# A change to a kernel

A Trainium2 kernel in Tile for eight cores. Each change is traced through the code before it is run; then its result is given, and at the end why.

## The inputs

From the reference program:

~~~python
kernel_name = 'mk_adaln_d1_jaxref_r8_62244c'
~~~

The reference program's inputs, by name, type and shape, before any split over the cores:

~~~text
L0_attn_x: bfloat16 [32, 256, 128]
L0_attn_Wq: bfloat16 [128, 1024]
L0_attn_Wkv: bfloat16 [128, 2048]
L0_attn_Wo: bfloat16 [1024, 128]
L0_attn_bo: bfloat16 [128]
L0_ffn_w_gate: bfloat16 [352, 128]
L0_ffn_w_up: bfloat16 [352, 128]
L0_ffn_w_down: bfloat16 [128, 352]
L0_c: bfloat16 [32, 128]
L0_wmod: bfloat16 [128, 768]
~~~

## The kernel

This version passes the check below. Lines that stand in the diff are not repeated here, as marked.

~~~python
from contextlib import ExitStack
from concourse import mybir
import concourse.bass as bass
AF = mybir.ActivationFunctionType
ALU = mybir.AluOpType
AX = mybir.AxisListType
BF = mybir.dt.bfloat16
F16 = mybir.dt.float16
F32 = mybir.dt.float32
U16 = mybir.dt.uint16
U32 = mybir.dt.uint32
NB = 4
H = 16
I = 352
NBLK = I // 16
SHARD = ("core_a", "core_b", "hbm")
def input_shard_spec():
    return {
        "L0_attn_x": (SHARD, None, None),
        "L0_c": (SHARD, None),
    }
def bc(ap, axis, n):
    u = ap.unsqueeze(axis)
    shape = list(u.shape)
    shape[axis] = n
    return u.to_broadcast(shape)
def quant32(nc, pool, src, out, nblk, te, tag):
    v = src.rearrange("p (b j) -> p b j", j=16)
    sc = pool.tile([128, nblk], F32, name=tag + "sc")
    nsc = pool.tile([128, nblk], F32, name=tag + "nsc")
    inv = pool.tile([128, nblk], F32, name=tag + "inv")
    xn = pool.tile([128, nblk, 16], F32, name=tag + "xn")
    T = pool.tile([128, nblk, 16], F32, name=tag + "T")
    y = pool.tile([128, nblk, 16], F32, name=tag + "y")
    nc.vector.tensor_reduce(sc[:], v, AX.X, ALU.max, apply_absolute_value=True)
    nc.vector.tensor_scalar(sc[:], sc[:], 1.0 / 6.0, 1e-12, ALU.mult, ALU.max)
    nc.vector.tensor_scalar(nsc[:], sc[:], 1.0 + 2.0 ** -21, None, ALU.mult)
    nc.vector.reciprocal(inv[:], nsc[:])
    yield
    te.tensor_tensor(xn[:], v, bc(inv[:], 2, 16), ALU.mult)
    nc.vector.tensor_scalar(T[:].bitcast(U32), xn[:].bitcast(U32), 0x7F800000, 0x00400000,
                            ALU.bitwise_and, ALU.bitwise_or)
    nc.vector.tensor_scalar(T[:], T[:], 1.5, float(2 ** 22), ALU.max, ALU.mult)
    yield
    te.tensor_tensor(y[:], T[:], xn[:], ALU.add)
    te.tensor_tensor(y[:], y[:], T[:], ALU.subtract)
    yield
    te.tensor_tensor(out, y[:], bc(sc[:], 2, 16), ALU.mult)
    yield
def kernel(tc, ins, outs):
    nc = tc.nc
    x_d, wq_d, wkv_d, wo_d, bo_d = (ins["L0_attn_" + n] for n in ("x", "Wq", "Wkv", "Wo", "bo"))
    wg_d, wu_d, wd_d = (ins["L0_ffn_w_" + n] for n in ("gate", "up", "down"))
    c_d, wmod_d = ins["L0_c"], ins["L0_wmod"]
    out = outs[0]
# ... lines 56 to 83 stand in the diff
            nc.sync.dma_start(out=wgu[0:96, 3 * i + 2, :], in_=w[256:352, :])
        wdn = cst.tile([128, I], BF, name="wdn")
        nc.sync.dma_start(out=wdn[:], in_=wd_d[:, :])
        wo = cst.tile([128, 8, 128], BF, name="wo")
# ... lines 88 to 130 stand in the diff
            nc.gpsimd.tensor_scalar(ab[:], ab[:], 0.25, None, ALU.max)
            nc.gpsimd.tensor_tensor(gv, ab[:], sg[:], ALU.mult)
            nc.gpsimd.tensor_scalar(mc[:, 5, :], mc[:, 5, :], 0.5, None, ALU.mult)
            yield
            pt = psM.tile([16, 128], F32, name="mm")
            nc.tensor.transpose(pt[:], mc[:, 2:6, :].rearrange("p k b -> p (k b)"), id32[:])
            mT = cst.tile([16, 128], F32, name="mT")
# ... lines 138 to 143 stand in the diff
        def prep_ffn_weights():
            wguq = cst.tile([128, 6, 128], F16, name="wguq")
            nc.gpsimd.memset(wgu[96:128, 2, :], 0.0)
# ... lines 147 to 154 stand in the diff
                    n = 128 if c < 2 else 96
                    nc.tensor.transpose(pw[:, c, 0:n], wguq[0:n, 3 * t + c, :], id16[0:n, 0:n])
                o = wT[:, t, :].rearrange("p (j b) -> p b j", j=16)
# ... lines 158 to 188 stand in the diff
                                 bias=mc[:, 0, b:b + 1])
# ... lines 190 to 406 stand in the diff
                    try:
# ... lines 408 to 457 stand in the diff
~~~

## The check

Each version is built for the chip and then run in the instruction-level simulator with its race detector on. The run must end, and the outputs must be finite and agree with the reference within bounds. A version can fail by a data race, a semaphore race, a deadlock, NaN or inf, wrong values, a read of memory that it has not written, or a refusal by the build. The simulator fills memory that was never written with NaN and refuses most reads of bytes that still belong to an earlier tile. Tile gives a tile its slot at its first write; tiles of one tag take their slots in the order in which the code first writes them, while other ready work may be reordered; a deadlock over slots is found when the kernel is built.

## Change 1, to the kernel above

~~~diff
--- before.py
+++ after.py
@@ -56,28 +56,30 @@
     mod_d = nc.dram_tensor("mod_scratch", [16 * 128], F32, kind="Internal")
     with ExitStack() as st:
         cst = st.enter_context(tc.sbuf_pool(name="cst", bufs=1))
-        wrk = st.enter_context(tc.sbuf_pool(name="wrk", bufs=2))
+        wrk = st.enter_context(tc.sbuf_pool(name="wrk", bufs=3))
         att = st.enter_context(tc.sbuf_pool(name="att", bufs=2))
-        ptp = st.enter_context(tc.sbuf_pool(name="ptp", bufs=4))
-        psT = st.enter_context(tc.psum_pool(name="psT", bufs=2))
+        ptp = st.enter_context(tc.sbuf_pool(name="ptp", bufs=5))
+        psT = st.enter_context(tc.psum_pool(name="psT", bufs=3))
         psO = st.enter_context(tc.psum_pool(name="psO", bufs=1))
-        psQ = st.enter_context(tc.psum_pool(name="psQ", bufs=1))
-        psM = st.enter_context(tc.psum_pool(name="psM", bufs=2))
-        xs = [cst.tile([128, 2, 128], BF, name="x%d" % b) for b in range(NB)]
+        psQ = st.enter_context(tc.psum_pool(name="psQ", bufs=2))
+        psM = st.enter_context(tc.psum_pool(name="psM", bufs=1))
+        xall = cst.tile([128, NB, 2, 128], BF, name="xall")
+        xs = [xall[:, b] for b in range(NB)]
         xv = x_d[:, :, :].rearrange("b (q p) d -> b p q d", p=128)
-        nc.sync.dma_start(out=xs[0][:], in_=xv[0])
+        nc.sync.dma_start(out=xs[0], in_=xv[0])
         cT = cst.tile([128, NB], BF, name="cT")
         with nc.allow_non_contiguous_dma(reason="tiny"):
             nc.scalar.dma_start(out=cT[:], in_=c_d[:, :].rearrange("b d -> d b"))
         wmod = cst.tile([128, 768], BF, name="wmod")
-        nc.sync.dma_start(out=wmod[:], in_=wmod_d[:, :])
+        nc.scalar.dma_start(out=wmod[:, 0:256], in_=wmod_d[:, 0:256])
         wq = cst.tile([128, 1024], BF, name="wq")
-        nc.scalar.dma_start(out=wq[:], in_=wq_d[:, :])
         wkv = cst.tile([128, 2048], BF, name="wkv")
+        nc.sync.dma_start(out=wq[:], in_=wq_d[:, :])
         nc.sync.dma_start(out=wkv[:, 0:1024], in_=wkv_d[:, 0:1024])
         nc.sync.dma_start(out=wkv[:, 1024:2048], in_=wkv_d[:, 1024:2048])
+        nc.sync.dma_start(out=wmod[:, 256:768], in_=wmod_d[:, 256:768])
         for b in range(1, NB):
-            nc.sync.dma_start(out=xs[b][:], in_=xv[b])
+            nc.sync.dma_start(out=xs[b], in_=xv[b])
         wgu = cst.tile([128, 6, 128], BF, name="wgu")
         for i, w in enumerate((wg_d, wu_d)):
             nc.sync.dma_start(out=wgu[:, 3 * i:3 * i + 2, :], in_=w[0:256, :].rearrange("(c p) d -> p c d", p=128))
@@ -88,43 +90,59 @@
         nc.sync.dma_start(out=wo[:], in_=wo_d[:, :].rearrange("(c p) d -> p c d", p=128))
         bo = cst.tile([1, 128], BF, name="bo")
         nc.sync.dma_start(out=bo[:], in_=bo_d[:].unsqueeze(0))
+        junk = cst.tile([128, 512], BF, name="junk")
+        nc.vector.memset(junk[:], 0.0)
         id16 = cst.tile([128, 128], F16, name="id16")
         id32 = cst.tile([128, 128], F32, name="id32")
-        for t in (id16, id32):
+        idbf = cst.tile([128, 128], BF, name="idbf")
+        for t in (id16, id32, idbf):
             nc.gpsimd.memset(t[:], 1.0)
             nc.gpsimd.affine_select(t[:], t[:], pattern=[[-1, 128]], compare_op=ALU.is_equal, fill=0.0, base=0,
                                     channel_multiplier=1)
-        ones = cst.tile([1, 128], BF, name="ones")
+        ones = cst.tile([128, 128], BF, name="ones")
         nc.gpsimd.memset(ones[:], 1.0)
-        mhalf = cst.tile([128, 2], F32, name="mhalf")
+        one16 = cst.tile([1, 128], F16, name="one16")
+        nc.gpsimd.memset(one16[:], 1.0)
+        mhalf = cst.tile([128, 2 * NB], F32, name="mhalf")
         nc.gpsimd.memset(mhalf[:], -0.5)
-        junk = cst.tile([128, 512], BF, name="junk")
-        nc.vector.memset(junk[:], 0.0)
+        Vs = [cst.tile([128, 2, H, 65], F16, name="V%d" % i) for i in range(2)]
+        hqs = [cst.tile([128, 2, 384], F16, name="hq%d" % i) for i in range(2)]
+        for i in range(2):
+            nc.gpsimd.memset(Vs[i][:, :, :, 64:65], 1.0)
+            nc.gpsimd.memset(hqs[i][:, :, I:384], 0.0)
         pj = psQ.tile([128, 512], F32, name="qk")
-        for i in range(20):
+        for i in range(8):
             nc.tensor.matmul(pj[:], junk[:, 0:128], junk[:], start=True, stop=True)
         th = cst.tile([128, NB], F32, name="th")
         nc.scalar.activation(th[:], cT[:], AF.Tanh, scale=0.5)
         sl = cst.tile([128, NB], F32, name="sl")
-        nc.vector.scalar_tensor_tensor(sl[:], th[:], 1.0, cT[:], ALU.add, ALU.mult)
-        nc.vector.tensor_scalar(sl[:], sl[:], 0.5, None, ALU.mult)
         parts = cst.tile([128, 3, NB], BF, name="parts")
-        for i in range(3):
-            nc.vector.tensor_copy(parts[:, i, :], sl[:])
-            if i < 2:
-                nc.vector.tensor_tensor(sl[:], sl[:], parts[:, i, :], ALU.subtract)
-        pm = psM.tile([128, 6, NB], F32, name="mm")
-        for c in range(6):
+        mc = cst.tile([128, 6, NB], F32, name="mc")
+        def mod_first():
+            nc.vector.tensor_scalar(th[:], th[:], 1.0, 0.5, ALU.add, ALU.mult)
+            nc.vector.tensor_tensor(sl[:], th[:], cT[:], ALU.mult)
             for i in range(3):
-                nc.tensor.matmul(pm[:, c, :], wmod[:, 128 * c:128 * c + 128], parts[:, i, :], start=i == 0, stop=i == 2)
-        mc = cst.tile([128, 6, NB], F32, name="mc")
-        nc.vector.tensor_copy(mc[:], pm[:])
-        nc.vector.tensor_scalar(mc[:, 1:5:3, :], mc[:, 1:5:3, :], 1.0, None, ALU.add)
+                nc.vector.tensor_copy(parts[:, i, :], sl[:])
+                if i < 2:
+                    nc.vector.tensor_tensor(sl[:], sl[:], parts[:, i, :], ALU.subtract)
+            mod_mm(0, 2)
+            nc.vector.tensor_scalar(mc[:, 1, :], mc[:, 1, :], 1.0, None, ALU.add)
+        def mod_mm(c0, c1):
+            pm = psM.tile([128, c1 - c0, NB], F32, name="mm")
+            for c in range(c0, c1):
+                for i in range(3):
+                    nc.tensor.matmul(pm[:, c - c0, :], wmod[:, 128 * c:128 * c + 128], parts[:, i, :], start=i == 0,
+                                     stop=i == 2)
+            nc.vector.tensor_copy(mc[:, c0:c1, :], pm[:])
         modb = cst.tile([128, 4, NB, 128], F32, name="modb")
-        def mod_broadcast():
+        mod16 = cst.tile([128, 2, NB, 128], F16, name="mod16")
+        def mod_rest():
+            mod_mm(2, 6)
+            yield
             gv = mc[:, 2:6:3, :]
             sg = wrk.tile([128, 2, NB], F32, name="sg")
             ab = wrk.tile([128, 2, NB], F32, name="ab")
+            nc.gpsimd.tensor_scalar(mc[:, 4, :], mc[:, 4, :], 1.0, None, ALU.add)
             nc.gpsimd.tensor_scalar(sg[:], gv, 0.0, 2.0, ALU.is_ge, ALU.mult)
             nc.gpsimd.tensor_scalar(sg[:], sg[:], 1.0, None, ALU.subtract)
             nc.gpsimd.tensor_tensor(ab[:], gv, sg[:], ALU.mult)
@@ -138,6 +156,8 @@
             nc.vector.tensor_copy(mT[:], pt[:])
             nc.sync.dma_start(out=mod_d[:].rearrange("(r d) -> r d", r=16), in_=mT[:])
             nc.sync.dma_start(out=modb[:].rearrange("p k b d -> p (k b d)"), in_=mod_d[:].partition_broadcast(128))
+            yield
+            nc.gpsimd.tensor_copy(mod16[:], modb[:, 0:4:3])
             yield
         wT = cst.tile([128, 2, I], F16, name="wT")
         wdT = cst.tile([128, 3, 128], F16, name="wdT")
@@ -147,8 +167,9 @@
             nc.gpsimd.memset(wgu[96:128, 5, :], 0.0)
             yield from quant32(nc, cst, wgu[:].rearrange("p c d -> p (c d)"),
                                wguq[:].rearrange("p c (b j) -> p (c b) j", j=16), 48, nc.gpsimd, "qg")
-            wdq = cst.tile([128, 16, NBLK], F16, name="wdq")
-            yield from quant32(nc, cst, wdn[:], wdq[:].rearrange("p j b -> p b j"), NBLK, nc.gpsimd, "qd")
+            wdq = cst.tile([128, 384], F16, name="wdq")
+            nc.gpsimd.memset(wdq[:, I:384], 0.0)
+            yield from quant32(nc, cst, wdn[:], wdq[:, 0:I].rearrange("p (j b) -> p b j", j=16), NBLK, nc.gpsimd, "qd")
             for t in range(2):
                 pw = psM.tile([128, 3, 128], F16, name="mm")
                 for c in range(3):
@@ -158,31 +179,36 @@
                 nc.scalar.copy(o, pw[:].rearrange("p c d -> p (c d)")[:, 0:I].rearrange("p (b j) -> p b j", j=16))
                 yield
             pw = psM.tile([128, 3, 128], F16, name="mm")
-            wf = wdq[:].rearrange("p j b -> p (j b)")
             for c in range(3):
-                n = 128 if c < 2 else 96
-                nc.tensor.transpose(pw[0:n, c, :], wf[:, 128 * c:128 * c + n], id16[:])
-            nc.scalar.copy(wdT[:, 0:2, :], pw[:, 0:2, :])
-            nc.scalar.copy(wdT[0:96, 2, :], pw[0:96, 2, :])
-            yield
-        def ln_stats(src, tag):
-            mv = wrk.tile([128, 2, 2], F32, name=tag + "mv")
-            for t in range(2):
+                nc.tensor.transpose(pw[:, c, :], wdq[:, 128 * c:128 * c + 128], id16[:])
+            nc.scalar.copy(wdT[:], pw[:])
+            yield
+        def stats(src, T, mv, tag):
+            for t in range(T):
                 s6 = wrk.tile([128, 6], F32, name=tag + "s6")
                 nc.vector.bn_stats(s6[:], src[:, t, :])
                 nc.vector.bn_aggr(mv[:, t, :], s6[:])
-            rs = wrk.tile([128, 2], F32, name=tag + "rs")
-            nc.vector.tensor_scalar(rs[:], mv[:, :, 1], 1e-5, None, ALU.add)
-            nc.gpsimd.tensor_tensor(rs[:], rs[:], mhalf[:], ALU.pow)
-            return mv, rs
+        def rstd(rs, var, n):
+            nc.vector.tensor_scalar(rs, var, 1e-5, None, ALU.add)
+            nc.gpsimd.tensor_tensor(rs, rs, mhalf[:, 0:n], ALU.pow)
+        mv1 = cst.tile([128, 2 * NB, 2], F32, name="mv1")
+        rs1 = cst.tile([128, 2 * NB], F32, name="rs1")
+        def ln1(b0, b1):
+            for b in range(b0, b1):
+                stats(xs[b], 2, mv1[:, 2 * b:2 * b + 2, :], "l1")
+            rstd(rs1[:, 2 * b0:2 * b1], mv1[:, 2 * b0:2 * b1, 1], 2 * (b1 - b0))
         QT, KT, V = {}, {}, {}
+        def ecopy(e, out, in_):
+            if e == "a":
+                nc.scalar.copy(out, in_)
+            else:
+                nc.vector.tensor_copy(out, in_)
         def qkv(b):
-            mv, rs = ln_stats(xs[b], "l1")
             hh = wrk.tile([128, 2, 128], F16, name="hh")
             ph = psQ.tile([128, 2, 128], F16, name="qk")
             for t in range(2):
-                nc.vector.tensor_scalar(hh[:, t, :], xs[b][:, t, :], mv[:, t, 0:1], rs[:, t:t + 1],
-                                        ALU.subtract, ALU.mult)
+                nc.vector.tensor_scalar(hh[:, t, :], xs[b][:, t, :], mv1[:, 2 * b + t, 0:1],
+                                        rs1[:, 2 * b + t:2 * b + t + 1], ALU.subtract, ALU.mult)
                 nc.tensor.transpose(ph[:, t, :], hh[:, t, :], id16[:])
             hT = att.tile([128, 256], F16, name="hT")
             nc.scalar.activation(hT[:], ph[:].rearrange("p t q -> p (t q)"), AF.Identity, scale=mc[:, 1, b:b + 1],
@@ -190,217 +216,254 @@
             yield
             QT[b] = att.tile([128, 8, 256], F16, name="QT")
             KT[b] = att.tile([128, 8, 256], F16, name="KT")
-            V[b] = att.tile([128, 2, H, 65], F16, name="V")
-            nc.gpsimd.memset(V[b][:, :, :, 64:65], 1.0)
-            for c in range(0, 8, 2):
-                for dst, w in ((QT[b], wq), (KT[b], wkv)):
+            V[b] = Vs[b % 2]
+            def qk(c):
+                for dst, w, e in ((QT[b], wq, "a"), (KT[b], wkv, "v")):
                     pq = psQ.tile([128, 2, 256], F32, name="qk")
                     for k in range(2):
                         nc.tensor.matmul(pq[:, k, :], w[:, 128 * (c + k):128 * (c + k) + 128], hT[:], start=True, stop=True)
-                    if w is wq:
-                        nc.scalar.copy(dst[:, c:c + 2, :], pq[:])
-                    else:
-                        nc.vector.tensor_copy(dst[:, c:c + 2, :], pq[:])
+                    ecopy(e, dst[:, c:c + 2, :], pq[:])
                     yield
-            for hf in range(2):
+            def vv(hf):
                 for t in range(2):
                     pv = psQ.tile([128, 512], F32, name="qk")
                     nc.tensor.matmul(pv[:], hT[:, 128 * t:128 * t + 128], wkv[:, 1024 + 512 * hf:1536 + 512 * hf],
                                      start=True, stop=True)
-                    vo, vi = V[b][:, t, 8 * hf:8 * hf + 8, 0:64], pv[:].rearrange("p (h d) -> p h d", d=64)
-                    if t:
-                        nc.scalar.copy(vo, vi)
-                    else:
-                        nc.vector.tensor_copy(vo, vi)
+                    ecopy("va"[t], V[b][:, t, 8 * hf:8 * hf + 8, 0:64], pv[:].rearrange("p (h d) -> p h d", d=64))
                     yield
-        PT, gms, gmT = {}, {}, {}
-        G = cst.tile([128, 8 * NB], F32, name="G")
-        rcs = cst.tile([128, 2 * NB, 2, 8], F32, name="rcs")
+            yield from qk(0)
+            yield from vv(0)
+            yield from qk(2)
+            yield from vv(1)
+            yield from qk(4)
+            yield from qk(6)
+        PT, PD, gms, gmT, ex = {}, {}, {}, {}, {}
+        POS = psO.tile([128, 2, 512], F32, name="pos")
+        chk = cst.tile([128, NB, 4, 2, 4], F32, name="chk")
+        rcs = cst.tile([128, NB, 4, 2, 4], F32, name="rcs")
         def s_max(n):
             b, p = divmod(n, 8)
             g, j = divmod(n, 4)
             if j == 0:
                 gms[g] = att.tile([128, 2, 128], BF, name="gm")
                 nc.gpsimd.memset(gms[g][:], 0.0)
-            S = psT.tile([128, 2, 2, 256], F32, name="ST")
+            S = [psT.tile([128, 2, 256], F32, name="ST") for _ in range(2)]
             for t in range(2):
                 for a in range(2):
                     r = slice(64 * a, 64 * a + 64)
-                    nc.tensor.matmul(S[:, a, t, :], QT[b][r, p, 128 * t:128 * t + 128], KT[b][r, p, :],
+                    nc.tensor.matmul(S[a][:, t, :], QT[b][r, p, 128 * t:128 * t + 128], KT[b][r, p, :],
                                      start=True, stop=True)
             for a in range(2):
-                nc.vector.tensor_reduce(gms[g][:, :, 64 * a + j], S[:, a], AX.X, ALU.max)
+                nc.vector.tensor_reduce(gms[g][:, :, 64 * a + j], S[a][:], AX.X, ALU.max)
             if j == 3:
-                pg = psO.tile([128, 2, 128], BF, name="po")
+                pg = psM.tile([128, 2, 128], BF, name="mm")
                 for t in range(2):
-                    nc.tensor.transpose(pg[:, t, :], gms[g][:, t, :], ex["idbf"][:])
+                    nc.tensor.transpose(pg[:, t, :], gms[g][:, t, :], idbf[:])
                 gmT[g] = att.tile([128, 256], BF, name="gmT")
                 nc.vector.tensor_copy(gmT[g][:], pg[:].rearrange("p t q -> p (t q)"))
-        def scores(n, exact=False):
-            b, p = divmod(n, 8)
-            g, j = divmod(n, 4)
-            ST = psT.tile([128, 2, 512], F32, name="ST")
-            PT[n] = ptp.tile([128, 2, 512], BF, name="PT")
+        def diag(pt, ps, i0, i1):
+            v = pt[:].rearrange("p a (c q) -> p a c q", c=4)[:, :, i0:i1 + 1:i1 - i0, :]
+            nc.gpsimd.affine_select(ps[:], v, pattern=[[0, 2], [0, 2], [1, 128]], compare_op=ALU.is_ge, fill=0.0,
+                                    base=0, channel_multiplier=-1)
+        def scores(b, p, exact=False):
+            g, j = divmod(8 * b + p, 4)
+            ST = [psT.tile([128, 512], F32, name="ST") for _ in range(2)]
+            pt = ptp.tile([128, 2, 512], BF, name="PT")
+            pd = ptp.tile([128, 2, 2, 128], BF, name="PD")
             for k in range(2):
                 for a in range(2):
                     r = slice(64 * a, 64 * a + 64)
-                    nc.tensor.matmul(ST[:, a, 256 * k:256 * k + 256], KT[b][r, p, 128 * k:128 * k + 128],
+                    nc.tensor.matmul(ST[a][:, 256 * k:256 * k + 256], KT[b][r, p, 128 * k:128 * k + 128],
                                      QT[b][r, p, :], start=True, stop=not exact)
-                for a in range(2):
-                    r = slice(64 * a, 64 * a + 64)
-                    if exact:
-                        nc.tensor.matmul(ST[:, a, 256 * k:256 * k + 256], ex["sel"][r, j, :], gmT[g][r, :],
+                if exact:
+                    for a in range(2):
+                        r = slice(64 * a, 64 * a + 64)
+                        nc.tensor.matmul(ST[a][:, 256 * k:256 * k + 256], ex["sel"][r, j, :], gmT[g][r, :],
                                          start=False, stop=True)
-            nc.scalar.activation(PT[n][:], ST[:], AF.Exp, scale=0.125, accum_out=G[:, n:n + 1])
-            dv = PT[n][:].rearrange("p a (c q) -> p a c q", c=4)[:, :, 0:4:3, :]
-            nc.gpsimd.affine_select(dv, dv, pattern=[[0, 2], [0, 2], [1, 128]], compare_op=ALU.is_ge, fill=0.0,
-                                    base=0, channel_multiplier=-1)
-        pos, on = {}, {}
-        def pv(n):
-            b, p = divmod(n, 8)
-            g, j = divmod(n, 4)
-            if j == 0:
-                pos[g] = att.tile([128, 2, 4, 130], F32, name="pos")
-            if p == 0:
-                on[b] = att.tile([128, 2, 1024], F16, name="on")
-            po = psO.tile([128, 2, 2, 65], F32, name="po")
             for a in range(2):
-                h = 2 * p + a
-                nc.tensor.matmul(po[:, 0, a, :], PT[n][:, a, 0:128], V[b][:, 0, h, :], start=True, stop=True)
-                nc.tensor.matmul(po[:, 1, a, :], PT[n][:, a, 128:256], V[b][:, 0, h, :], start=True, stop=False)
-                nc.tensor.matmul(po[:, 1, a, :], PT[n][:, a, 384:512], V[b][:, 1, h, :], start=False, stop=True)
-            nc.scalar.copy(pos[g][:, :, j, :], po[:].rearrange("p t a d -> p t (a d)"))
-            if j == 3:
-                pg = pos[g][:].rearrange("p t j (a d) -> p t (j a) d", a=2)
-                rc = rcs[:, g]
-                nc.vector.tensor_scalar(rc, pg[:, :, :, 64], 1e-8, None, ALU.add)
-                nc.vector.reciprocal(rc, rc)
+                nc.scalar.activation(pt[:, a, :], ST[a][:], AF.Exp, scale=0.125)
+            diag(pt, pd, 0, 3)
+            for a in range(2):
                 for t in range(2):
-                    nc.gpsimd.tensor_tensor(
-                        on[b][:, t, 512 * (g % 2):512 * (g % 2) + 512].rearrange("p (h d) -> p h d", d=64),
-                        pg[:, t, :, 0:64], bc(rc[:, t, :], 2, 64), ALU.mult)
-        res = [cst.tile([128, 2, 128], BF, name="res%d" % b) for b in range(NB)]
-        every = [cst.tile([128, 8, 256], BF, name="every%d" % b) for b in range(NB)]
-        def post(b):
-            pw = psM.tile([128, 2, 128], F32, name="mm")
-            for t in range(2):
-                pt = psM.tile([128, 8, 128], F16, name="mm")
+                    for k in range(2):
+                        i = 128 * (2 * k + t)
+                        PT[b, p, a, k, t] = pt[:, a, i:i + 128]
+                    PD[b, p, a, t] = pd[:, a, t, :]
+        def scores_half(b, p, t):
+            ST = [psT.tile([128, 512], F32, name="ST") for _ in range(2)]
+            pt = ptp.tile([128, 2, 512], BF, name="PT")
+            pd = ptp.tile([128, 2, 2, 128], BF, name="PD")
+            for e in range(2):
+                for k in range(2):
+                    for a in range(2):
+                        r = slice(64 * a, 64 * a + 64)
+                        i = 256 * e + 128 * k
+                        nc.tensor.matmul(ST[a][:, i:i + 128], KT[b][r, p + e, 128 * k:128 * k + 128],
+                                         QT[b][r, p + e, 128 * t:128 * t + 128], start=True, stop=True)
+            for a in range(2):
+                nc.scalar.activation(pt[:, a, :], ST[a][:], AF.Exp, scale=0.125)
+            diag(pt, pd, t, 2 + t)
+            for a in range(2):
+                for e in range(2):
+                    for k in range(2):
+                        i = 256 * e + 128 * k
+                        PT[b, p + e, a, k, t] = pt[:, a, i:i + 128]
+                    PD[b, p + e, a, t] = pd[:, a, e, :]
+        on = [cst.tile([128, 2, 1024], F16, name="on%d" % b) for b in range(NB)]
+        def pv(b, p, ts):
+            for a in range(2):
+                h, j = 2 * p + a, 2 * (p % 2) + a
+                v0, v1 = V[b][:, 0, h, :], V[b][:, 1, h, :]
+                for t in ts:
+                    o, f = POS[:, t, 65 * j:65 * j + 65], POS[:, t, 260 + j:261 + j]
+                    if t == 0:
+                        nc.tensor.matmul(o, PD[b, p, a, 0], v0, start=True, stop=True)
+                    else:
+                        nc.tensor.matmul(o, PT[b, p, a, 0, 1], v0, start=True, stop=False)
+                        nc.tensor.matmul(o, PD[b, p, a, 1], v1, start=False, stop=True)
+                    for k in range(2):
+                        nc.tensor.matmul(f, PT[b, p, a, k, t], ones[:, 0:1], start=k == 0, stop=k == 1)
+        def norm(b, u, ts):
+            w = slice(ts[0], ts[-1] + 1)
+            rc = rcs[:, b, u, w, :]
+            nc.vector.tensor_scalar(rc, POS[:, w, 64:260:65], 1e-8, None, ALU.add)
+            nc.vector.reciprocal(rc, rc)
+            nc.vector.tensor_tensor(on[b][:, w, 256 * u:256 * u + 256].rearrange("p t (h d) -> p t h d", d=64),
+                                    POS[:, w, 0:260].rearrange("p t (h d) -> p t h d", d=65)[:, :, :, 0:64],
+                                    bc(rc, 3, 64), ALU.mult)
+            nc.vector.scalar_tensor_tensor(chk[:, b, u, w, :], POS[:, w, 260:264], 1.0, rc, ALU.add, ALU.mult)
+        PIECES = [(b, (0, 1)) for b in range(NB - 1)] + [(NB - 1, (0,)), (NB - 1, (1,))]
+        res = [cst.tile([128, len(ts), 128], BF, name="res%d" % i) for i, (b, ts) in enumerate(PIECES)]
+        every = [cst.tile([128, 8, 128 * len(ts)], BF, name="every%d" % i) for i, (b, ts) in enumerate(PIECES)]
+        wob, bog, wdb = {}, {}, {}
+        def scale_weights(b):
+            wob[b] = cst.tile([128, 8, 128], F16, name="wob%d" % b)
+            nc.vector.tensor_tensor(wob[b][:], wo[:], bc(mod16[:, 0, b, :], 1, 8), ALU.mult)
+            bog[b] = cst.tile([1, 128], F16, name="bog%d" % b)
+            nc.gpsimd.tensor_tensor(bog[b][:], bo[:], mod16[0:1, 0, b, :], ALU.mult)
+            wdb[b] = cst.tile([128, 3, 128], F16, name="wdb%d" % b)
+            nc.gpsimd.tensor_tensor(wdb[b][:], wdT[:], bc(mod16[:, 1, b, :], 1, 3), ALU.mult)
+            yield
+        def post(i, tail=False):
+            b, ts = PIECES[i]
+            T, w = len(ts), slice(ts[0], ts[-1] + 1)
+            te = nc.vector if tail else nc.gpsimd
+            def mm(shape, dt):
+                pool, tag = ((psM, "mm"), (psM, "mm"), (psM, "mm"), (psQ, "qk"), (psT, "ST"))[i]
+                return pool.tile(shape, dt, name=tag)
+            x1 = wrk.tile([128, T, 128], F32, name="x1")
+            for t in ts:
+                pt = mm([128, 8, 128], F16)
                 for c in range(8):
                     nc.tensor.transpose(pt[:, c, :], on[b][:, t, 128 * c:128 * c + 128], id16[:])
                 oT = wrk.tile([128, 8, 128], F16, name="oT")
                 nc.vector.tensor_copy(oT[:], pt[:])
+                pw = POS[:, 1, 264:392]
                 for c in range(8):
-                    nc.tensor.matmul(pw[:, t, :], oT[:, c, :], wo[:, c, :], start=c == 0, stop=False)
-                nc.tensor.matmul(pw[:, t, :], ones[:], bo[:], start=False, stop=True)
+                    nc.tensor.matmul(pw, oT[:, c, :], wob[b][:, c, :], start=c == 0, stop=False)
+                nc.tensor.matmul(pw, one16[:], bog[b][:], start=False, stop=False)
+                nc.tensor.matmul(pw, idbf[:], xs[b][:, t, :], start=False, stop=True)
+                nc.scalar.copy(x1[:, t - ts[0], :], pw)
                 yield
-            x1 = wrk.tile([128, 2, 128], F32, name="x1")
-            nc.vector.tensor_tensor(x1[:], pw[:], bc(modb[:, 0, b, :], 1, 2), ALU.mult)
-            nc.gpsimd.tensor_tensor(x1[:], x1[:], xs[b][:], ALU.add)
-            yield
-            mv, rs = ln_stats(x1, "l2")
-            h2 = wrk.tile([128, 2, 128], F32, name="h2")
-            for t in range(2):
+            mv = wrk.tile([128, T, 2], F32, name="mv2")
+            rs = wrk.tile([128, T], F32, name="rs2")
+            stats(x1, T, mv, "l2")
+            rstd(rs[:], mv[:, :, 1], T)
+            yield
+            h2 = wrk.tile([128, T, 128], F32, name="h2")
+            for t in range(T):
                 nc.vector.tensor_scalar(h2[:, t, :], x1[:, t, :], mv[:, t, 0:1], rs[:, t:t + 1], ALU.subtract, ALU.mult)
-            nc.gpsimd.tensor_tensor(h2[:], h2[:], bc(modb[:, 2, b, :], 1, 2), ALU.mult)
-            nc.gpsimd.tensor_tensor(h2[:], h2[:], bc(modb[:, 1, b, :], 1, 2), ALU.add)
-            yield
-            h2q = wrk.tile([128, 2, 128], F16, name="h2q")
+            te.tensor_tensor(h2[:], h2[:], bc(modb[:, 2, b, :], 1, T), ALU.mult)
+            te.tensor_tensor(h2[:], h2[:], bc(modb[:, 1, b, :], 1, T), ALU.add)
+            yield
+            h2q = wrk.tile([128, T, 128], F16, name="h2q")
             yield from quant32(nc, wrk, h2[:].rearrange("p t d -> p (t d)"),
-                               h2q[:].rearrange("p t (b j) -> p (t b) j", j=16), 16, nc.gpsimd, "q2")
-            ph = psM.tile([128, 2, 128], F16, name="mm")
-            for t in range(2):
+                               h2q[:].rearrange("p t (b j) -> p (t b) j", j=16), 8 * T, te, "q2")
+            ph = mm([128, T, 128], F16)
+            for t in range(T):
                 nc.tensor.transpose(ph[:, t, :], h2q[:, t, :], id16[:])
-            h2T = wrk.tile([128, 2, 128], F16, name="h2T")
+            h2T = wrk.tile([128, T, 128], F16, name="h2T")
             nc.scalar.copy(h2T[:], ph[:])
             yield
-            h3 = wrk.tile([128, 2, I], F32, name="h3")
-            for t in range(2):
-                pg = psM.tile([128, I], F32, name="mm")
-                pu = psM.tile([128, I], F32, name="mm")
-                nc.tensor.matmul(pg[:], h2T[:, t, :], wT[:, 0, :], start=True, stop=True)
-                nc.tensor.matmul(pu[:], h2T[:, t, :], wT[:, 1, :], start=True, stop=True)
-                tg = wrk.tile([128, I], F32, name="tg")
-                nc.scalar.activation(tg[:], pg[:], AF.Tanh, scale=0.5)
-                nc.vector.scalar_tensor_tensor(tg[:], tg[:], 1.0, pg[:], ALU.add, ALU.mult)
-                nc.vector.tensor_tensor(h3[:, t, :], tg[:], pu[:], ALU.mult)
-                yield
-            sc = wrk.tile([128, 2, NBLK], F32, name="q3sc")
-            inv = wrk.tile([128, 2, NBLK], F32, name="q3inv")
+            h3 = wrk.tile([128, T, I], F32, name="h3")
+            for t in range(T):
+                for f in (0, 176):
+                    gu = mm([128, 2, 176], F32)
+                    for k in range(2):
+                        nc.tensor.matmul(gu[:, k, :], h2T[:, t, :], wT[:, k, f:f + 176], start=True, stop=True)
+                    tg = wrk.tile([128, 176], F32, name="tg")
+                    nc.scalar.activation(tg[:], gu[:, 0, :], AF.Tanh, scale=0.5)
+                    nc.vector.scalar_tensor_tensor(tg[:], tg[:], 1.0, gu[:, 0, :], ALU.add, ALU.mult)
+                    nc.vector.tensor_tensor(h3[:, t, f:f + 176], tg[:], gu[:, 1, :], ALU.mult)
+                    yield
+            sc = wrk.tile([128, T, NBLK], F32, name="q3sc")
+            inv = wrk.tile([128, T, NBLK], F32, name="q3inv")
             hv = h3[:].rearrange("p t (j b) -> p t j b", j=16)
-            sc16 = wrk.tile([128, 2, NBLK], F16, name="q3sh")
+            sc16 = wrk.tile([128, T, NBLK], F16, name="q3sh")
             nc.vector.tensor_reduce(sc[:], h3[:].rearrange("p t (j b) -> p t b j", j=16), AX.X, ALU.max,
                                     apply_absolute_value=True)
             nc.vector.tensor_scalar(sc[:], sc[:], 1.0 / 6.0, 2e-12, ALU.mult, ALU.max)
             nc.vector.reciprocal(inv[:], sc[:])
             nc.vector.tensor_copy(sc16[:], sc[:])
             yield
-            xn = wrk.tile([128, 2, 16, NBLK], F16, name="q3xn")
-            T = wrk.tile([128, 2, 16, NBLK], F16, name="q3T")
-            hq = wrk.tile([128, 2, 16, NBLK], F16, name="q3hq")
-            nc.gpsimd.tensor_tensor(xn[:], hv, bc(inv[:], 2, 16), ALU.mult)
-            yield
-            nc.vector.tensor_scalar(T[:].bitcast(U16), xn[:].bitcast(U16), 0x7C00, 0x0200,
+            xn = wrk.tile([128, T, 16, NBLK], F16, name="q3xn")
+            Tm = wrk.tile([128, T, 16, NBLK], F16, name="q3T")
+            hq = hqs[i % 2]
+            te.tensor_tensor(xn[:], hv, bc(inv[:], 2, 16), ALU.mult)
+            yield
+            nc.vector.tensor_scalar(Tm[:].bitcast(U16), xn[:].bitcast(U16), 0x7C00, 0x0200,
                                     ALU.bitwise_and, ALU.bitwise_or)
-            nc.vector.tensor_scalar(T[:], T[:], 1.5, 512.0, ALU.max, ALU.mult)
-            nc.vector.tensor_tensor(xn[:], T[:], xn[:], ALU.add)
-            nc.vector.tensor_tensor(xn[:], xn[:], T[:], ALU.subtract)
-            nc.vector.tensor_tensor(hq[:], xn[:], bc(sc16[:], 2, 16), ALU.mult)
-            yield
-            py = psM.tile([128, 2, 128], F32, name="mm")
-            for t in range(2):
-                pt = psM.tile([128, 3, 128], F16, name="mm")
-                hf = hq[:, t].rearrange("p j b -> p (j b)")
-                hT = wrk.tile([128, 3, 128], F16, name="h3T")
+            nc.vector.tensor_scalar(Tm[:], Tm[:], 1.5, 512.0, ALU.max, ALU.mult)
+            nc.vector.tensor_tensor(xn[:], Tm[:], xn[:], ALU.add)
+            nc.vector.tensor_tensor(xn[:], xn[:], Tm[:], ALU.subtract)
+            nc.vector.tensor_tensor(hq[:, 0:T, 0:I].rearrange("p t (j b) -> p t j b", j=16), xn[:], bc(sc16[:], 2, 16),
+                                    ALU.mult)
+            yield
+            pt = mm([128, T, 3, 128], F16)
+            for t in range(T):
                 for c in range(3):
-                    n = 128 if c < 2 else 96
-                    nc.tensor.transpose(pt[0:n, c, :], hf[:, 128 * c:128 * c + n], id16[:])
-                nc.scalar.copy(hT[:, 0:2, :], pt[:, 0:2, :])
-                nc.scalar.copy(hT[0:96, 2, :], pt[0:96, 2, :])
+                    nc.tensor.transpose(pt[:, t, c, :], hq[:, t, 128 * c:128 * c + 128], id16[:])
+            hT = wrk.tile([128, T, 3, 128], F16, name="h3T")
+            nc.scalar.copy(hT[:], pt[:])
+            yield
+            py = mm([128, T, 128], F32)
+            for t in range(T):
                 for c in range(3):
-                    n = 128 if c < 2 else 96
-                    nc.tensor.matmul(py[:, t, :], hT[0:n, c, :], wdT[0:n, c, :], start=c == 0, stop=c == 2)
-            yield
-            yv = wrk.tile([128, 2, 128], F32, name="yv")
-            nc.vector.tensor_tensor(yv[:], py[:], bc(modb[:, 3, b, :], 1, 2), ALU.mult)
-            nc.vector.tensor_tensor(res[b][:], yv[:], x1[:], ALU.add)
-            inc = cc.remote_dma_broadcast_einops(every[b][:], res[b][:].rearrange("p t d -> p (t d)"),
-                                                 remote_sem=cc.sems[b], repeat="R p f -> S p R f")
-            cc.wait_inc(cc.sems[b], inc, acquire=[every[b][:]])
-            for t in range(2):
+                    nc.tensor.matmul(py[:, t, :], hT[:, t, c, :], wdb[b][:, c, :], start=c == 0, stop=c == 2)
+            nc.vector.tensor_tensor(res[i][:], py[:], x1[:], ALU.add)
+            yield
+            inc = cc.remote_dma_broadcast_einops(every[i][:], res[i][:].rearrange("p t d -> p (t d)"),
+                                                 remote_sem=cc.sems[i], repeat="R p f -> S p R f")
+            cc.wait_inc(cc.sems[i], inc, acquire=[every[i][:]])
+            for k, t in enumerate(ts):
                 nc.sync.dma_start(out=out[b:32:4, 128 * t:128 * t + 128, :].rearrange("r p d -> p r d"),
-                                  in_=every[b][:, :, 128 * t:128 * t + 128])
-            yield
-        ex = {}
+                                  in_=every[i][:, :, 128 * k:128 * k + 128])
+            yield
         flags = cst.tile([128, 2], BF, name="flags")
         fall = cst.tile([128, 8, 2], BF, name="fall")
         tot = cst.tile([128, 1], F32, name="tot")
         bad = cst.tile([1, 1], mybir.dt.int32, name="bad")
+        NP = len(PIECES)
         def check():
-            gr = wrk.tile([128, 2], F32, name="gr")
-            nc.vector.tensor_reduce(gr[:, 0:1], G[:], AX.X, ALU.max)
-            nc.vector.tensor_reduce(gr[:, 1:2], rcs[:].rearrange("p g t h -> p (g t h)"), AX.X, ALU.max)
-            nc.vector.tensor_scalar(gr[:], gr[:], 1e30, None, ALU.min)
-            yield
-            pt = psM.tile([2, 128], F32, name="mm")
-            nc.tensor.transpose(pt[:], gr[:], id32[:])
-            m2 = wrk.tile([2, 1], F32, name="m2")
-            nc.vector.tensor_reduce(m2[:], pt[:], AX.X, ALU.max)
-            yield
-            pr = psM.tile([1, 2], F32, name="mm")
-            nc.tensor.transpose(pr[:], m2[:], id32[0:2, 0:2])
-            mr = wrk.tile([1, 2], F32, name="mr")
-            nc.vector.tensor_copy(mr[:], pr[:])
-            nc.vector.tensor_scalar(mr[:, 0:1], mr[:, 0:1], 1.0, 1e-8, ALU.add, ALU.mult)
-            nc.vector.tensor_tensor(mr[:, 0:1], mr[:, 0:1], mr[:, 1:2], ALU.mult)
+            ok = wrk.tile([128, 32 * NB], F32, name="ok")
+            o2 = wrk.tile([128, 1], F32, name="o2")
+            ob = wrk.tile([128, 1], BF, name="ob")
+            nc.vector.tensor_scalar(ok[:], chk[:].rearrange("p b u t h -> p (b u t h)"), 2.0 ** -8 * 1e8, None, ALU.is_le)
+            nc.vector.scalar_tensor_tensor(ok[:], rcs[:].rearrange("p b u t h -> p (b u t h)"), 1e-30, ok[:],
+                                           ALU.is_ge, ALU.mult)
+            nc.vector.tensor_reduce(o2[:], ok[:], AX.X, ALU.min)
+            nc.vector.tensor_copy(ob[:], o2[:])
+            yield
+            pr = psM.tile([1, 1], F32, name="mm")
+            nc.tensor.matmul(pr[:], ob[:], ones[:, 0:1], start=True, stop=True)
             nc.vector.memset(flags[:], 0.0)
-            nc.vector.tensor_scalar(flags[0:1, 0:1], mr[:, 0:1], 2.0 ** -8, None, ALU.is_le)
-            yield
-            inc = cc.remote_dma_broadcast_einops(fall[:], flags[:], remote_sem=cc.sems[NB], repeat="R p f -> S p R f")
-            cc.wait_inc(cc.sems[NB], inc, acquire=[fall[:]])
+            nc.vector.tensor_scalar(flags[0:1, 0:1], pr[:], 127.5, None, ALU.is_ge)
+            yield
+            inc = cc.remote_dma_broadcast_einops(fall[:], flags[:], remote_sem=cc.sems[NP], repeat="R p f -> S p R f")
+            cc.wait_inc(cc.sems[NP], inc, acquire=[fall[:]])
             nc.vector.tensor_reduce(tot[0:1, :], fall[0:1, :, 0], AX.X, ALU.add)
             nc.vector.tensor_scalar(bad[:], tot[0:1, :], 7.5, None, ALU.is_le)
             yield
-        N = 8 * NB
         def step(gens, k=1):
             for _ in range(k):
                 for g in list(gens):
@@ -408,50 +471,74 @@
                         next(g)
                     except StopIteration:
                         gens.remove(g)
+        def drain(*gens):
+            for g in gens:
+                for _ in g:
+                    pass
+        ln1(0, 1)
+        mod_first()
         with tc.collective(replica_groups=[list(range(8))], shared_outs=[e[:] for e in every] + [fall[:]],
-                           sems=NB + 1) as cc:
-            bg = [mod_broadcast(), prep_ffn_weights()]
-            for _ in qkv(0):
-                pass
-            pre, posts = [], []
-            for n in range(N + 1):
-                if n < N:
-                    if n % 8 == 0 and n // 8 + 1 < NB:
-                        pre.append(qkv(n // 8 + 1))
-                    scores(n)
-                if n >= 1:
-                    pv(n - 1)
-                    if n % 8 == 0:
-                        posts.append(post(n // 8 - 1))
+                           sems=NP + 1) as cc:
+            bg = [mod_rest(), prep_ffn_weights()]
+            pre, posts = [qkv(0)], []
+            step(pre, 5)
+            ln1(1, NB)
+            units = [("f", b, p) for b in range(NB - 1) for p in range(8)]
+            units += [("h", NB - 1, p, t) for t in range(2) for p in range(0, 8, 2)]
+            def finish(x):
+                if x[0] == "f":
+                    _, b, p = x
+                    pv(b, p, (0, 1))
+                    if p % 2:
+                        norm(b, p // 2, (0, 1))
+                    if p == 7:
+                        posts.append(post(b))
+                else:
+                    _, b, p, t = x
+                    pv(b, p, (t,))
+                    pv(b, p + 1, (t,))
+                    norm(b, p // 2, (t,))
+                    if p == 6:
+                        posts.append(post(NB - 1 + t, tail=t == 1))
+            for n, x in enumerate(units):
+                if x[1] + 1 < NB and x[2] == 0:
+                    pre.append(qkv(x[1] + 1))
+                if x[0] == "f":
+                    scores(x[1], x[2])
+                else:
+                    scores_half(*x[1:])
+                if n:
+                    finish(units[n - 1])
                 step(pre, 2)
-                step(bg, 1)
-                if n >= 12:
-                    step(posts[:1], 2)
-                    while posts and posts[0].gi_frame is None:
-                        posts.pop(0)
+                step(bg, 2)
+                if n % 8 == 6:
+                    if n == 6:
+                        drain(*bg)
+                    drain(scale_weights(n // 8))
+                if posts and n > 12:
+                    step(posts[:1], 3)
+                    posts[:] = [g for g in posts if g.gi_frame is not None]
+            finish(units[-1])
             posts.append(check())
             while posts:
                 step(posts, 1)
         flag = nc.values_load(bad[0:1, 0:1], min_val=0, max_val=1)
         with tc.If(flag != 0):
-            ex["idbf"] = cst.tile([128, 128], BF, name="idbf")
-            nc.vector.tensor_copy(ex["idbf"][:], id16[:])
             ex["sel"] = cst.tile([128, 4, 128], BF, name="sel")
             nc.gpsimd.memset(ex["sel"][:], -1.0)
             for hf in (0, 64):
                 v = ex["sel"][hf:hf + 64]
                 nc.gpsimd.affine_select(v, v, pattern=[[-1, 4], [0, 128]], compare_op=ALU.is_equal, fill=0.0, base=0,
                                         channel_multiplier=1)
-            with tc.collective(replica_groups=[list(range(8))], shared_outs=[e[:] for e in every], sems=NB) as cc:
+            with tc.collective(replica_groups=[list(range(8))], shared_outs=[e[:] for e in every], sems=NP) as cc:
                 for b in range(NB):
-                    for _ in qkv(b):
-                        pass
+                    drain(qkv(b))
                     for g in range(2):
-                        ns = range(8 * b + 4 * g, 8 * b + 4 * g + 4)
-                        for n in ns:
-                            s_max(n)
-                        for n in ns:
-                            scores(n, True)
-                            pv(n)
-                    for _ in post(b):
-                        pass
+                        for p in range(4 * g, 4 * g + 4):
+                            s_max(8 * b + p)
+                        for p in range(4 * g, 4 * g + 4):
+                            scores(b, p, True)
+                            pv(b, p, (0, 1))
+                            if p % 2:
+                                norm(b, p // 2, (0, 1))
+                    drain(*[post(i) for i, x in enumerate(PIECES) if x[0] == b])
~~~

### Trace

1. Hunks, in order.
 - Pools: wrk 3, ptp 5, psT 3, psQ 2, psM 1. `xs` become views of `xall`. `wmod` loads in two DMAs.
 - Setup: `idbf`, wide `ones`, `one16`, `mhalf` of 8 columns, persistent `Vs` and `hqs`. Modulation splits into `mod_first`, `mod_mm`, `mod_rest`, with `mod16` new.
 - FFN prep: `wdq` padded to 384, `wdT` written whole.
 - Layer norm: `mv1`, `rs1`, `ln1`. `qkv` reordered; V from `Vs[b % 2]`.
 - Scores: one-bank ST tiles, `PD` for the masked diagonal, `scores_half`. `pv` writes the one tile `POS`; `norm`, `chk`, `rcs`.
 - `PIECES` (5), `scale_weights`, `post` with pools chosen by piece, `check` with sems NP+1, new main loop and fallback.

2. PSUM banks. ST is `[128, 512]` F32, 2 KiB: 3 banks. `POS` is `[128, 2, 512]` F32: 2 banks. psQ 2, psM 1. The sum is 8, exactly the count. Every `mm` shape fits: `[128, 8, 128]` F16 is 2048 B, `[128, T, 3, 128]` F16 is 1536 B, `[128, 2, 176]` F32 is 1408 B. No overflow.

3. SBUF, roughly: cst about 105 KiB (`on` 16, `every` 16, `modb` 8, `wob` 8, `Vs` 8.1, quant scratch 14), wrk about 17.6 x 3, att 19, ptp 15. This is about 192 KiB against about 208, more than 5 KiB clear.

4. psM now has one slot. Does any "mm" tile stay live over a yield while another is first written? `pm` ends in `tensor_copy(mc[:, c0:c1, :], pm[:])`; `ph`, `pt`, `gu`, `py`, `pr` and the prep `pw` are all consumed before their next yield. The long-lived attention projection moved to `POS[:, 1, 264:392]`. No cycle over one slot.

5. ST: `scores` takes 2 of 3 slots; the next call takes slot 3 and then slot 1, freed by the first `exp`. Piece 4 uses "ST" only after the last unit, piece 3 uses "qk" after qkv(3) is over. Closed.

6. qkv segments: hT 1, qk(0) 2, vv(0) 2, qk(2) 2, vv(1) 2, qk(4) 2, qk(6) 2, total 13. `step(pre, 5)` leaves qk(0) and vv(0) done. Then n=0 reaches 7, n=1 reaches 9, n=2 reaches 11, n=3 reaches 13. Unit 2 needs qk(2): done at n=0. pv of p=4 at n=5 needs vv(1): done at n=1. Unit 4 needs qk(4): n=2. qkv(1) gets 16 steps by n=7. qkv(3) starts at n=16 and ends by n=22, before the half units at 24.

7. `Vs[0]` is reused by qkv(2), appended at n=8. At n=8 the order is `scores`, `finish(units[7])`, `step(pre, 2)`, so the last reader pv(0, 7) is traced before vv(0) of batch 2 writes at n=9. The ones column 64 is memset once and never overwritten: copies go to `0:64`. QT has two slots, and batch 0's last reader is at n=7. Closed.

8. Indices of PT and PD. In `scores` column 256k+128t is `128 * (2 * k + t)`; `diag(pt, pd, 0, 3)` takes blocks 0 and 3, which are (k,t)=(0,0) and (1,1). In `scores_half`, column 256e+128k, and `diag(pt, pd, t, 2 + t)` slices t:t+3:2, giving blocks t and t+2, which have k=t for e=0,1. Matches `pd[:, a, e, :]`. For o, pv for t=0 uses only PD 0; for t=1 it uses PT(0,1) and PD 1. Causal sums are right.

9. POS columns: j=2(p%2)+a, so o spans 0:260, f 260:264, pw 264:392. `64:260:65` gives 64, 129, 194, 259. norm reads only after the odd p, and for halves after p+1, with `w` limited to the half. All bytes read are written.

10. POS written-bits. Three kinds of group share bank 1, and the Trainium skill's PSUM page says a `first_mm` clears the bits of the whole bank in the quadrants written, so another start inside an open group makes that group overwrite. In code order o(t=1) is start, stop; f is k=0, k=1; pw is ten matmuls in one segment. Each group closes before the next opens. Could the scheduler lift f, ready after `exp`, ahead of the PD matmul that waits for `affine_select`? The PE pair would have to lose its order on one tensor and bank. Tile keeps same-bank TensorE instructions of a tensor in queue order, so code order stands if that covers disjoint columns. This is the riskiest point, and the printed lines do not show a break.

11. Cross-engine on POS: VectorE norm, ScalarE `copy(x1..., pw)` and PE writes all touch one tensor, and bank tracking serializes two engines in one bank. Row tiles: a=0 and a=1 write separate ST tiles, so no same-bank row-tile pair arises within one call.

12. Engine legality. GpSimd operands: `bog`, `wdb`, `mod16`, `h2`, `xn`, all SBUF; the old x1 path from PSUM moved to PE plus ScalarE. VectorE two-input instructions have one PSUM input each (`POS` with `rc`, `gu` with `tg`, `py` with `x1`). Identity matmul `idbf` times `xs` adds the residual in BF; dtypes pair up within each matmul.

13. Modulation: mc row 1 gets +1 in `mod_first`, row 4 in `mod_rest`; gates are rows 2 and 5. `modb[:, 0:4:3]` picks 0 and 3, those gates, after the DMA. `wo`, `bo` and `wdT` are scaled by them; row 5 still has the 0.5 for the doubled h3. `mhalf[:, 0:n]` needs at most 6 of 8. The algebra is unchanged, with fp16 rounding added.

14. Padding: `wdq[:, I:384]` and `hqs[i][:, :, I:384]` are zeroed, so K=128 in the third chunk reads finite zeros.

15. Order of names: `drain(*bg)` at n=6 precedes `scale_weights(0)`; then 14, 22, 30. A T=2 post has 19 segments. post(0) runs n=13 to 19, post(1) 20 to 26, post(2) from 27 with 15 segments by the end. `wob[1]`, `wob[2]` and `wob[3]` exist before their posts.

16. At the tail posts 2, 3, 4 and check run together. Three x1 tiles are live and wrk has three slots. `hqs[0]` is shared by pieces 2 and 4: piece 2 writes in segment 16 and reads in 17, and it is 15 segments ahead. `hqs[1]`: piece 1 is over before piece 3. Closed.

17. check: `(f + 1) * rc <= 2^-8 * 1e8` equals the old test per row; `chk` and `rcs` are filled for all b, u, t. The count by matmul is 128, tested against 127.5. Sems: pieces 0 to 4 and index 5, NP+1=6. The fallback uses NP. Each wait has its own semaphore and `acquire`, in the earlier form. `every[i]` widths 256 or 128 match `res[i]`.

18. Weighing: banks, slots, indices and writers all close. The riskiest access is the shared bank 1 of `POS`, closed by code order of contiguous groups and same-bank order on TensorE; after that, the added fp16 rounding ahead of block quantization. A pass is forecast.

Verdict before the run: it passes the check (chance of passing: 74 in 100).

### Result

The version passed the check.

## Why change 1 passed

A near version deadlocked:

~~~text
concourse.bass_interp.DeadlockException: Deadlock detected!
Tile x1_1878 (needed by I-1879, InstTensorCopy from kernel.py::370) is waiting for a slot of tag 'x1' (without tag= or offset=, a tile's tag is its name) of pool 'wrk' (bufs=2); all of that tag's slots are held by x1_1862, x1_1864.
If the tiles on a line above must be live at the same time, raise bufs= for their tag or give some of them another tag.
Core 0, ins I-1905, InstBNStats from kernel.py::189 deadlocked waiting for instruction I-1879, InstTensorCopy from kernel.py::370 to complete in instruction I-1905
[cut]
~~~

From that version to this one (the hunks that bear on the fault; 4 others are left out):

~~~diff
--- before.py
+++ after.py
@@ -57,5 +57,5 @@
     with ExitStack() as st:
         cst = st.enter_context(tc.sbuf_pool(name="cst", bufs=1))
-        wrk = st.enter_context(tc.sbuf_pool(name="wrk", bufs=2))
+        wrk = st.enter_context(tc.sbuf_pool(name="wrk", bufs=3))
         att = st.enter_context(tc.sbuf_pool(name="att", bufs=2))
         ptp = st.enter_context(tc.sbuf_pool(name="ptp", bufs=5))
@@ -361,13 +359,11 @@
                 oT = wrk.tile([128, 8, 128], F16, name="oT")
                 nc.vector.tensor_copy(oT[:], pt[:])
-                pw = POS[:, t, 264:392]
+                pw = POS[:, 1, 264:392]
                 for c in range(8):
                     nc.tensor.matmul(pw, oT[:, c, :], wob[b][:, c, :], start=c == 0, stop=False)
                 nc.tensor.matmul(pw, one16[:], bog[b][:], start=False, stop=False)
                 nc.tensor.matmul(pw, idbf[:], xs[b][:, t, :], start=False, stop=True)
+                nc.scalar.copy(x1[:, t - ts[0], :], pw)
                 yield
-            x1 = wrk.tile([128, T, 128], F32, name="x1")
-            nc.scalar.copy(x1[:], POS[:, w, 264:392])
-            yield
             mv = wrk.tile([128, T, 2], F32, name="mv2")
             rs = wrk.tile([128, T], F32, name="rs2")
@@ -515,9 +511,11 @@
                     finish(units[n - 1])
                 step(pre, 2)
-                step(bg, 1)
-                if n % 8 == 4 and n // 8 < NB:
+                step(bg, 2)
+                if n % 8 == 6:
+                    if n == 6:
+                        drain(*bg)
                     drain(scale_weights(n // 8))
                 if posts and n > 12:
-                    step(posts[:1], 2)
+                    step(posts[:1], 3)
                     posts[:] = [g for g in posts if g.gi_frame is not None]
             finish(units[-1])
@@ -533,8 +531,7 @@
                 nc.gpsimd.affine_select(v, v, pattern=[[-1, 4], [0, 128]], compare_op=ALU.is_equal, fill=0.0, base=0,
                                         channel_multiplier=1)
-            on.clear()
             with tc.collective(replica_groups=[list(range(8))], shared_outs=[e[:] for e in every], sems=NP) as cc:
                 for b in range(NB):
-                    drain(scale_weights(b), qkv(b))
+                    drain(qkv(b))
                     for g in range(2):
                         for p in range(4 * g, 4 * g + 4):
~~~

The easiest place to break was the tail, where several posts are open at once. After `finish(units[-1])` the loop `while posts:` / `step(posts, 1)` advances every open post in turn. By code count post(2) still has segments left, and the two half-batch posts of batch 3 are open beside it. Each holds an `x1` until `nc.vector.tensor_tensor(res[i][:], py[:], x1[:], ALU.add)`. The rule, from the message and the statement of the check, is that, once all of a tag's slots are held, its next tile gets one only when a holder is released, and tiles of one tag take slots in written order.

Three live `x1` tiles need three slots; `tc.sbuf_pool(name="wrk", bufs=3)` gives them. The near version had `bufs=2`. Its message says `x1_1878` waits while `x1_1862` and `x1_1864` hold both slots, and that `InstBNStats` waits for the `InstTensorCopy`. Likely the holders are two other open posts, whose releasing adds come later in the code than the blocked copy.

The diff between the versions also steps posts three times a unit instead of two, so by code count fewer remain open at the tail, and writes `x1` inside the projection segments instead of in one after them. Which of these alone would suffice is not run.

On a chip. No chip run of this version is shown, and a pass in the simulator leaves that open.

The trace in hindsight. The forecast was right. Step 16 decided it: three live `x1` tiles, three slots, the very count the near version failed on.
Step 15's "A T=2 post has 19 segments" holds on a recount: 2 projection, 1 statistics, 1 h2, 4 in `quant32`, 1 transpose, 4 gate/up, 1 scales, 1 xn, 1 hq, 1 `h3T`, 1 `py`, 1 send, which is 19, so the count stands; with three steps a unit from n=13, post(0) does end at n=19.
Step 16's "piece 2 writes in segment 16 and reads in 17" was recounted as well: the `hq` write is in segment 16, and the transposes are in segment 17, so this stands too.
Step 12 is false at "dtypes pair up within each matmul": `wq` and `wkv` are BF against `hT` in F16, and `PT` and `PD` are BF against V in F16; the kernel before the change mixes the same pairs and passes, so the forecast does not turn on it.
Step 17 is false at "equals the old test per row": the old test multiplied the largest entry of `G`, a sum over queries for one key partition, by the largest `rcs`, while the new one multiplies each query's own sum over keys by its own `rc`; only the form of the bound is the same.
Step 10 rested on a guess about same-bank PE order; the pass shows only that the order this build produced gave right values in the simulator.

To carry over. When generators that hold a tile across yields are stepped together, count how many are open at the tail, where pacing ends, and compare that with the `bufs` of each tag they hold until a later segment.
